# Reordering of the per-tile stages on the tensor, scalar and vector engines in the routed-expert loop

A Trainium2 kernel in raw Bass, reviewed for correctness before it was run.

## The reference

~~~python
import numpy as np
import jax
import jax.numpy as jnp
def _softmax(x, axis=-1):
    return jax.nn.softmax(x, axis=axis)
def _gelu(x):
    return jax.nn.gelu(x, approximate=True)
def _silu(x):
    return jax.nn.silu(x)
def _sigmoid(x):
    return jax.nn.sigmoid(x)
def _layernorm(x, axis=-1, eps=1e-05):
    m = jnp.mean(x, axis=axis, keepdims=True)
    v = jnp.var(x, axis=axis, keepdims=True)
    return (x - m) / jnp.sqrt(v + eps)
def _scatter_add(tgt, idx, src, axis=0):
    return tgt.at[idx].add(src)
def _segment_sum(src, seg, n):
    return jax.ops.segment_sum(src, seg, n)
kernel_name = 'mk_flamingo_gated_d1_seqx_r8_08fc00'
def setup_inputs(seed: int=0):
    np.random.seed(seed)
    _w = jnp.asarray
    def _rec_inputs():
        import jax
        import jax.numpy as jnp
        _rk = jax.random.key(seed)
        x = 7.22e-05 + 1 * jax.random.normal(jax.random.fold_in(_rk, 1), (64, 128, 128), jnp.float32)
        _lenS = 128 - jax.random.randint(jax.random.fold_in(_rk, 7), (64,), 0, max(1, 128 // 4) + 1, jnp.int32)
        _lenS2 = 77 - jax.random.randint(jax.random.fold_in(_rk, 8), (64,), 0, max(1, 77 // 4) + 1, jnp.int32)
        _ctx_768P = jax.random.normal(jax.random.fold_in(_rk, 11), (64, 16, 96), jnp.float32)
        _ctx_768c = jax.random.dirichlet(jax.random.fold_in(_rk, 511), 0.3 * jnp.ones((16,), jnp.float32), (64, 77))
        _ctx_768t = jnp.einsum('bsk,bkd->bsd', _ctx_768c, _ctx_768P)
        _ctx_768t = _ctx_768t * jax.lax.rsqrt(jnp.mean(jnp.square(_ctx_768t)) + 1e-12) * 0.953939
        ctx_768 = -0.000191848 + 0.999787 * (_ctx_768t + 0.3 * jax.random.normal(jax.random.fold_in(_rk, 611), (64, 77, 96), jnp.float32))
        _g = jax.random.normal(jax.random.fold_in(_rk, 9001), (2, 1), jnp.float32)
        _g = jnp.sign(_g) * jnp.maximum(jnp.abs(_g), 1.0) + (_g == 0) * 1.0
        g_xattn = _g[0]
        g_ffn = _g[1]
        return (x, ctx_768, g_xattn, g_ffn)
    x, ctx_768, g_xattn, g_ffn = _rec_inputs()
    def _L0_xattn_setup():
        import jax, jax.numpy as jnp
        import numpy as np
        NUM_HEADS = 16
        CLAMP = 10000.0
        key = jax.random.key(seed)
        ks = jax.random.split(key, 8)
        B, Nq, Nkv, Cq, Ckv = (4, 256, 256, 128, 96)
        s_q = 1.0 / np.sqrt(Cq)
        s_kv = 1.0 / np.sqrt(Ckv)
        return {'query': jax.random.normal(ks[0], (B, Nq, Cq), jnp.float32), 'key_value': jax.random.normal(ks[1], (B, Nkv, Ckv), jnp.float32), 'Wq': jax.random.normal(ks[2], (Cq, Cq), jnp.float32) * s_q, 'bq': jnp.zeros((Cq,), jnp.float32), 'Wk': jax.random.normal(ks[3], (Ckv, Cq), jnp.float32) * s_kv, 'bk': jnp.zeros((Cq,), jnp.float32), 'Wv': jax.random.normal(ks[4], (Ckv, Cq), jnp.float32) * s_kv, 'bv': jnp.zeros((Cq,), jnp.float32), 'Wo': jax.random.normal(ks[5], (Cq, Cq), jnp.float32) * s_q, 'bo': jnp.zeros((Cq,), jnp.float32)}
    _L0_xattn_all = _L0_xattn_setup()
    _L0_xattn_in = {k: v for k, v in _L0_xattn_all.items() if k in ('Wq', 'bq', 'Wk', 'bk', 'Wv', 'bv', 'Wo', 'bo')}
    del _L0_xattn_all
    def _L0_ffn_setup():
        import jax, jax.numpy as jnp
        import numpy as np
        TOPK = 4
        key = jax.random.key(seed)
        ks = jax.random.split(key, 9)
        B, T, D = (4, 256, 128)
        E, H = (32, 128)
        HS = H * TOPK
        s = lambda k, shape, fan: jax.random.normal(k, shape, dtype=jnp.float32) / np.sqrt(fan)
        return {'x': jax.random.normal(ks[0], (B, T, D), dtype=jnp.float32), 'router_w': s(ks[1], (E, D), D), 'router_bias': jnp.zeros((E,), dtype=jnp.float32), 'gate_w': s(ks[2], (E, H, D), D), 'up_w': s(ks[3], (E, H, D), D), 'down_w': s(ks[4], (E, D, H), H), 'sgate_w': s(ks[5], (HS, D), D), 'sup_w': s(ks[6], (HS, D), D), 'sdown_w': s(ks[7], (D, HS), HS)}
    _L0_ffn_all = _L0_ffn_setup()
    _L0_ffn_in = {k: v for k, v in _L0_ffn_all.items() if k in ('router_w', 'router_bias', 'gate_w', 'up_w', 'down_w', 'sgate_w', 'sup_w', 'sdown_w')}
    del _L0_ffn_all
    return {'x': x, 'ctx_768': ctx_768, 'g_xattn': g_xattn, 'g_ffn': g_ffn, 'L0_xattn_Wq': _L0_xattn_in['Wq'], 'L0_xattn_bq': _L0_xattn_in['bq'], 'L0_xattn_Wk': _L0_xattn_in['Wk'], 'L0_xattn_bk': _L0_xattn_in['bk'], 'L0_xattn_Wv': _L0_xattn_in['Wv'], 'L0_xattn_bv': _L0_xattn_in['bv'], 'L0_xattn_Wo': _L0_xattn_in['Wo'], 'L0_xattn_bo': _L0_xattn_in['bo'], 'L0_ffn_router_w': _L0_ffn_in['router_w'], 'L0_ffn_router_bias': _L0_ffn_in['router_bias'], 'L0_ffn_gate_w': _L0_ffn_in['gate_w'], 'L0_ffn_up_w': _L0_ffn_in['up_w'], 'L0_ffn_down_w': _L0_ffn_in['down_w'], 'L0_ffn_sgate_w': _L0_ffn_in['sgate_w'], 'L0_ffn_sup_w': _L0_ffn_in['sup_w'], 'L0_ffn_sdown_w': _L0_ffn_in['sdown_w']}
def reference(x, ctx_768, g_xattn, g_ffn, L0_xattn_Wq, L0_xattn_bq, L0_xattn_Wk, L0_xattn_bk, L0_xattn_Wv, L0_xattn_bv, L0_xattn_Wo, L0_xattn_bo, L0_ffn_router_w, L0_ffn_router_bias, L0_ffn_gate_w, L0_ffn_up_w, L0_ffn_down_w, L0_ffn_sgate_w, L0_ffn_sup_w, L0_ffn_sdown_w):
    import jax
    import jax.numpy as jnp
    def _L0_xattn_ref(query, key_value, Wq, bq, Wk, bk, Wv, bv, Wo, bo):
        import jax, jax.numpy as jnp
        import numpy as np
        NUM_HEADS = 16
        CLAMP = 10000.0
        B, Nq, Cq = query.shape
        Nkv = key_value.shape[1]
        H = NUM_HEADS
        D = Cq // H
        scale = D ** (-0.5)
        q = (query @ Wq + bq).reshape(B, Nq, H, D).transpose(0, 2, 1, 3)
        k = (key_value @ Wk + bk).reshape(B, Nkv, H, D).transpose(0, 2, 1, 3)
        v = (key_value @ Wv + bv).reshape(B, Nkv, H, D).transpose(0, 2, 1, 3)
        attn = jnp.einsum('bhqd,bhkd->bhqk', q, k) * scale
        attn = jnp.clip(attn, -CLAMP, CLAMP)
        attn = jax.nn.softmax(attn, axis=-1)
        attn = jnp.where(jnp.any(jnp.isnan(attn)), jnp.asarray(1.0 / Nkv, attn.dtype), attn)
        x = jnp.einsum('bhqk,bhkd->bqhd', attn, v).reshape(B, Nq, Cq)
        return x @ Wo + bo
    def _L0_ffn_ref(x, router_w, router_bias, gate_w, up_w, down_w, sgate_w, sup_w, sdown_w):
        import jax, jax.numpy as jnp
        import numpy as np
        TOPK = 4
        B, T, D = x.shape
        flat = x.reshape(B * T, D)
        logits = flat.astype(jnp.float32) @ router_w.T + router_bias
        scores = jax.nn.softmax(logits, axis=-1)
        topk_scores, topk_idx = jax.lax.top_k(scores, TOPK)
        topk_scores = topk_scores / jnp.clip(topk_scores.sum(axis=-1, keepdims=True), 1e-12, None)
        h = jax.nn.silu(jnp.einsum('nd,ehd->neh', flat, gate_w)) * jnp.einsum('nd,ehd->neh', flat, up_w)
        expert_out = jnp.einsum('neh,edh->ned', h, down_w)
        sel = jnp.take_along_axis(expert_out, topk_idx[:, :, None], axis=1)
        out = (sel * topk_scores.astype(flat.dtype)[:, :, None]).sum(axis=1)
        out = out + jax.nn.silu(flat @ sgate_w.T) * (flat @ sup_w.T) @ sdown_w.T
        return out.reshape(B, T, D)
    x = x + jnp.tanh(g_xattn[0]) * _L0_xattn_ref(_layernorm(x, axis=-1), ctx_768, L0_xattn_Wq, L0_xattn_bq, L0_xattn_Wk, L0_xattn_bk, L0_xattn_Wv, L0_xattn_bv, L0_xattn_Wo, L0_xattn_bo)
    x = x + jnp.tanh(g_ffn[0]) * _L0_ffn_ref(_layernorm(x, axis=-1), L0_ffn_router_w, L0_ffn_router_bias, L0_ffn_gate_w, L0_ffn_up_w, L0_ffn_down_w, L0_ffn_sgate_w, L0_ffn_sup_w, L0_ffn_sdown_w)
    return x
_drawn_inputs = setup_inputs
def setup_inputs(seed=0):
    import zlib
    import numpy as np
    out = dict(_drawn_inputs(seed))
    spreads = {'L0_xattn_bq': (0.0, 0.1),
     'L0_xattn_bk': (0.0, 0.1),
     'L0_xattn_bv': (0.0, 0.1),
     'L0_xattn_bo': (0.0, 0.1),
     'L0_ffn_router_bias': (0.0, 0.1)}
    factors = {}
    for name, (base, spread) in spreads.items():
        noise = np.random.default_rng([zlib.crc32(name.encode()), seed]).standard_normal(out[name].shape)
        drawn = base * np.exp(spread * noise) if base else spread * noise
        out[name] = jnp.asarray(drawn.astype(out[name].dtype))
    for name, factor in factors.items():
        out[name] = (out[name] * factor).astype(out[name].dtype)
    return out
~~~

## The kernel before

This version passed the check below.

Parts that the change does not touch are left out, as marked.

~~~python
from contextlib import ExitStack
import concourse.bass as bass
from concourse import mybir
F32 = mybir.dt.float32
BF16 = mybir.dt.bfloat16
U32 = mybir.dt.uint32
I32 = mybir.dt.int32
ALU = mybir.AluOpType
ACT = mybir.ActivationFunctionType
AX_X = mybir.AxisListType.X
B, T, D = 64, 128, 128
NKV, CKV = 77, 96
NH = 16
HD = D // NH
CLAMP = 10000.0
EPS = 1e-5
E, H = 32, 128
TOPK = 4
HS = 512
NS = HS // 128
TOKENS = B * T
CHUNKS = B // 4
ROW = D + 1
STRIDE = TOKENS + 128
DUMMY = E * STRIDE
XROWS = DUMMY + 128
TILES = 288
U3 = 8
TG = TILES // U3
PADS_SP = 20
NOWHERE = 1 << 20
C_ID, C_TRI, C_ONE, C_IOTA, C_EOFF, C_T, C_DEST, C_STEP, C_PADD, C_P, C_MASK, C_IND, C_END = (
    0, 128, 256, 384, 416, 448, 458, 462, 466, 467, 468, 472, 484)
W_Q, W_O, W_R, W_SG, W_SU, W_SD, W_END = 0, 128, 256, 288, 800, 1312, 1824
V_RB, V_BO, V_BQ, V_GX, V_GF, V_END = 0, 32, 160, 161, 162, 163
GH = 4
NG = NH // GH
GK = GH * NKV
CH = -(-GK // 128)
LASTCH = GK - 128 * (CH - 1)
FILLS = NG * CH // 4
GC = GH * HD + GH
GS = 4 * GC
PROBS = NG * GK + 128 * CH - GK
def build(nc, x, ctxT, wk, wv, wts, vecs, consts, gu, dn, out):
    x_rows = nc.dram_tensor("x_rows", (XROWS, ROW), F32).ap()
    y_rows = nc.dram_tensor("y_rows", (TOKENS * TOPK, D), F32).ap()
    row_dram = nc.dram_tensor("row_dram", (TG, U3), I32).ap()
    exp_dram = nc.dram_tensor("exp_dram", (TG, U3 + 2), I32).ap()
    with ExitStack() as stack:
        def sb(name, shape, dt=F32):
            return stack.enter_context(nc.sbuf_tensor(name, shape, dt))
        def sem(name):
            return stack.enter_context(nc.semaphore(name))
# ... lines 55 to 145 left out
        ps = stack.enter_context(nc.psum_tensor("ps", [128, 8, 512], F32))
# ... lines 147 to 157 left out
        S = {n: sem(n) for n in names.split()}
# ... lines 159 to 169 left out
        def need(eng, s, count):
            if not isinstance(count, int) or count > 0:
                eng.wait_ge(s, count)
        passed = sem("passed")
        def need_first(eng, s, count):
            need(eng, s, count)
            if not isinstance(count, int):
                eng.sem_inc(passed, 1)
        def pipeline(eng, step):
# ... lines 179 to 185 left out
        def upto(m, u, each, slots=2):
            return each * ((m - u) // slots) if isinstance(m, int) else each // slots * (m - u)
        def counts(eng, j, last=0, dma=False):
            per_body, each = (1, 16) if dma else (U3 // 4, 1)
            return [each * (per_body * j + k) if isinstance(j, int) else eng.snap(each * (per_body * j + k))
                    for k in range(last + 1)]
        def tile_done(eng, places, n, u):
            need(eng, places[u % len(places)], n[u // len(places) + 1])
# ... lines 194 to 199 left out
        def _(sp):
# ... lines 201 to 214 left out
            def step(i, u, has):
                if has(2) and not (isinstance(i, int) and i < 0):
                    need(sp, kv_p, i + 1)
                    sp.dma_start(ctx_sb[:, u, :], ctxT[:, bass.ds((i + 2) * NKV, NKV)]).then_inc(ctx_in[u], 16)
# ... lines 219 to 224 left out
            with sp.Fori(0, PADS_SP) as e:
                first = sp.value_load(basei[0:1, bass.ds(e, 1)], min_val=0, max_val=XROWS - 128)
                sp.dma_start(x_rows[bass.ds(first, 128), :], pad[:, :]).then_inc(t_padded, 16)
            sp.wait_ge(t_tab, 2)
            sp.dma_start(row_dram, tab_r[0:TG, :]).then_inc(t_store, 16)
# ... lines 230 to 238 left out
            def load_tiles(j):
                firsts = numbers(sp, rows_sb, j, U3, XROWS - 128)
                n = counts(sp, j - 1, U3 // 4) if not isinstance(j, int) or j else [0] * U3
                for u in range(U3):
                    tile_done(sp, didx_d, n, u)
# ... lines 244 to 269 left out
        def _(pool):
# ... lines 271 to 277 left out
            def step(i, u, has):
                o = 1 - u
                if isinstance(i, int) and i in (-2, 0, 2):
                    for q in {-2: (0,), 0: (1,), 2: (2, 3)}[i]:
                        pool.wait_ge(s_x[q], 16)
# ... lines 283 to 326 left out
        def _(act):
# ... lines 328 to 348 left out
                    p = prob[:, u, 2 * n * GK:2 * (n + 1) * GK]
                    need(act, diff_d, 2 * i + n + 1)
                    nc.scalar.activation(p, p, ACT.Relu, scale=-1.0).then_inc(relu_d, 1)
                def exp(n):
                    p = prob[:, u, 2 * n * GK:2 * (n + 1) * GK]
                    need(act, relu_d, 2 * i + n + 1)
                    nc.scalar.activation(p, p, ACT.Exp, scale=-1.0).then_inc(exp_d, 1)
                if has(-1):
                    fill(0)
                if has(1):
                    need(act, xnT_p, i + 2)
                    need(act, q_p, i)
                    nc.scalar.copy(xnT[:, o, :], ps_f[:, 0:T]).then_inc(xnT_d, 1)
                if has(-2):
                    need(act, oT_p, i - 1)
                    need(act, y_p, i - 2)
                    nc.scalar.copy(oT[:, :], ps_b[:, 0:T]).then_inc(oT_d, 1)
                if has(-3):
                    need(act, ntop_d, i - 2)
                    need(act, gate_d, i - 3)
                    nc.scalar.activation(e4[:, :], top[:, 0:TOPK], ACT.Exp, bias=ntop[:, :],
                                         accum_out=se4[:, :]).then_inc(e4_d, 1)
                if has(-1):
                    fill(1)
                if has(1):
                    need(act, q_p, i + 2)
                    need(act, s_p, 2 * i)
                    for g in range(NG):
                        c = slice(GH * HD * g, GH * HD * (g + 1))
                        r = nc.scalar.activation(qT[c, o, g, :], ps_f[c, 0:T], ACT.Identity, bias=bq_s[c, :],
                                                 scale=HD ** -0.5)
                    r.then_inc(q_d, 1)
                if has(0):
                    relu(0)
                if has(-1):
                    fill(2)
                if has(-2):
                    need(act, mv2_d, i - 1)
                    need(act, x2_d, i - 2)
                    nc.scalar.activation(lv2[:, :], mv2[:, 1:2], ACT.Ln, bias=eps[:, :]).then_inc(lv2_d, 1)
                    need(act, lv2_d, i - 1)
                    nc.scalar.activation(rs2[:, :], lv2[:, :], ACT.Exp, scale=-0.5).then_inc(rs2_d, 1)
                if has(0):
                    relu(1)
                if has(0):
                    exp(0)
                if has(1):
                    need(act, vt_p, i + 2)
                    need(act, pv_p, FILLS * i)
                    nc.scalar.copy(vt[:, o, 0:CH - 1, :, 0:GH * HD],
                                   ps_f[:, 0:(CH - 1) * D].rearrange("p (c g d) -> p c g d", c=CH - 1, g=NG)
                                   ).then_inc(vt_d, 1)
                    nc.scalar.copy(vt[0:LASTCH, o, CH - 1, :, 0:GH * HD],
                                   ps_f[0:LASTCH, (CH - 1) * D:CH * D].rearrange("p (g d) -> p g d", g=NG)
                                   ).then_inc(vt_d, 1)
                if has(-2):
                    need(act, x2T_p, i - 1)
                    need(act, lg_p, i - 2)
                    nc.scalar.copy(x2T[:, :], ps_b[:, 0:T]).then_inc(x2T_d, 1)
                    nc.scalar.copy(x2T_all[:, bass.ds((i - 2) * T, T)], ps_b[:, 0:T]).then_inc(x2Ta_d, 1)
                if has(0):
                    exp(1)
            pipeline(act, step)
            nc.scalar.preload_act_table(ACT.Silu)
            def evac(n, u):
                tile_done(act, xT_p, n, u)
                nc.scalar.copy(xT[:, u % 2, :], bank[u % 2][:, 0:128]).then_inc(xT_d[u % 4], 1)
            def silu(n, u):
                tile_done(act, gu_p, n, u)
                nc.scalar.activation(sg[:, u % 2, :], bank[2 + u % 2][:, 0:H], ACT.Silu).then_inc(sg_d[u % 4], 1)
            def h_turned(n, u):
                tile_done(act, hT_p, n, u)
                nc.scalar.copy(hT[:, u % 2, :], bank[4 + u % 2][:, 0:128]).then_inc(hT_d[u % 4], 1)
            def body(j, first=False, last=False):
                n = counts(act, j, U3 // 4 + 1)
                for u in range(U3):
                    silu(n, u)
                    if not (last and u >= U3 - 2):
                        evac(n, u + 2)
                    if not (first and u == 0):
                        h_turned(n, u - 1)
            for u in range(2):
                evac(counts(act, 0, 1), u)
            body(0, first=True)
            with act.Fori(1, TG - 1) as j:
                body(j)
            body(TG - 1, last=True)
            h_turned(counts(act, TG - 1, U3 // 4), U3 - 1)
            def ssilu(n, u):
                need(act, sg_p, 2 * n + 1)
                need(act, hs_d, n - 1)
                nc.scalar.activation(ssg[:, u % 2, :], bank[u % 2][:, :], ACT.Silu).then_inc(ssg_d, 1)
            for n in range(4):
                ssilu(n, n)
            with act.Fori(1, B // 4) as j:
                for u in range(4):
                    ssilu(4 * j + u, u)
        @block.vector
        def _(dve):
            nc.vector.memset(prob[:, :, NG * GK:PROBS], 0.0).then_inc(s_zero, 1)
            nc.vector.memzero(vt[:, :, :, :, :]).then_inc(s_zero, 1)
            nc.vector.memzero(qT[:, :, :, :]).then_inc(s_zero, 1)
            nc.vector.memset(eps[:, :], EPS).then_inc(s_eps, 1)
            dve.wait_ge(s_cst, 16)
            nc.vector.tensor_copy(tri[:, :], cst[:, C_TRI:C_TRI + 128]).then_inc(s_tri, 1)
            nc.vector.tensor_copy(ones[:, :], cst[:, C_ONE:C_ONE + 128]).then_inc(s_tri, 1)
            nc.vector.tensor_copy(base[:, 0, :], cst[:, C_EOFF:C_EOFF + E]).then_inc(s_base0, 1)
            dve.wait_ge(s_zero, 3)
            for n in range(2):
                for g in range(NG):
                    r = nc.vector.tensor_copy(vt[:, n, :, g, GH * HD:GC],
                                              cst[:, C_IND:C_IND + CH * GH].rearrange("p (c a) -> p c a", c=CH))
            r.then_inc(s_zero, 1)
            dve.wait_ge(s_vec, 16)
            dve.wait_ge(s_tg, 1)
            nc.vector.tensor_scalar(bias2[:, :], vec[:, V_BO:V_BO + D], tg[:, 0:1], None, ALU.mult).then_inc(s_b2g, 1)
            dve.wait_ge(s_base0, 1)
            mask = cst[:, C_MASK:C_MASK + GH].unsqueeze(1).unsqueeze(3).broadcast_to([128, 2, GH, NKV])
            def step(i, u, has):
                o = 1 - u
                if isinstance(i, int) and i in (-2, 0, 2):
                    for q in {-2: (0,), 0: (1,), 2: (2, 3)}[i]:
                        dve.wait_ge(s_x[q], 16)
                if has(-2):
                    m = i - 2
                    ov = ps[:, 5:7, :].rearrange("p b n -> p (b n)")[:, 0:NG * GS].rearrange(
                        "p (g c) -> p g c", c=GS)
                    need(dve, pv_p, FILLS * (m + 1))
                    nc.vector.reciprocal(rden[:, :].rearrange("p (g a) -> p g a", a=GH),
                                         ov[:, :, GH * HD:GC]).then_inc(rden_d, 1)
                if has(2):
                    m = i + 2
                    nc.vector.bn_stats(st1[:, u, :], x_all[:, bass.ds(m * D, D)]).then_inc(st1_d, 1)
                if has(-2):
                    need(dve, rden_d, i - 1)
                    need(dve, oT_p, i - 2)
                    nc.vector.tensor_tensor(
                        o_sb[:, :].rearrange("p (g a d) -> p g a d", a=GH, d=HD),
                        ov[:, :, 0:GH * HD].rearrange("p g (a d) -> p g a d", a=GH),
                        rden[:, :].rearrange("p (g a) -> p g a", a=GH).unsqueeze(3).broadcast_to([128, NG, GH, HD]),
                        ALU.mult).then_inc(on_d, 1)
                if has(2):
                    need(dve, xn_d, i + 1)
                    need_first(dve, st1_d, i + 3)
                    nc.vector.bn_aggr(mv1[:, u, :], st1[:, u, :]).then_inc(mv1_d, 1)
                def maxima(n):
                    need(dve, s_p, 2 * i + n + 1)
                    nc.vector.reduce_max(mx[:, 2 * GH * n:2 * GH * (n + 1)].rearrange("p (g a) -> p g a", a=GH),
                                         ps[:, 2 * n:2 * n + 2, 0:GK].rearrange("p g (a k) -> p g a k", k=NKV),
                                         AX_X).then_inc(mx_d, 1)
                if has(0):
                    maxima(0)
                if has(1):
                    m = i + 1
                    need(dve, kv_p, m + 1)
                    need(dve, vt_p, m - 1)
                    nc.vector.tensor_tensor(
                        kvbd[:, o, :, :, :],
# ... lines 507 to 560 left out
                if has(-2):
                    need_first(dve, st2_d, i - 1)
                    nc.vector.bn_aggr(mv2[:, :], st2[:, :]).then_inc(mv2_d, 1)
                if has(0):
                    difference(1)
                if has(-3):
                    m, v = i - 3, o
                    need(dve, pos_d, m + 1)
                    nc.vector.tensor_tensor(prod[:, :, :], onehot[:, :, :],
                                            pos[:, :].unsqueeze(1).broadcast_to([128, TOPK, E]),
                                            ALU.mult).then_inc(prod_d, 1)
                if has(-2):
                    m = i - 2
                    need(dve, rs2_d, m + 1)
                    need(dve, sent[u], upto(m, u, 64))
                    nc.vector.tensor_scalar(payload[:, u, :, 0:D], xi.unsqueeze(1).broadcast_to([128, TOPK, D]),
                                            mv2[:, 0:1], rs2[:, :], ALU.subtract, ALU.mult).then_inc(x2_d, 1)
                if has(-3):
                    m, v = i - 3, o
                    need(dve, prod_d, m + 1)
                    nc.vector.reduce_sum(slotf[:, :], prod[:, :, :], AX_X).then_inc(slotf_d, 1)
                    need(dve, e4_d, m + 1)
                    nc.vector.reciprocal(rse4[:, :], se4[:, :]).then_inc(rse_d, 1)
                    need(dve, slotf_d, m + 1)
                    nc.vector.tensor_copy(slot[:, v, :], slotf[:, :]).then_inc(slot_d, 1)
                    need(dve, rse_d, m + 1)
                    nc.vector.tensor_scalar(gates[:, bass.ds(m * TOPK, TOPK)], e4[:, :], rse4[:, :], tg[:, 1:2],
                                            ALU.mult, ALU.mult).then_inc(gate_d, 1)
            pipeline(dve, step)
            steps = [0]
            def link(ins):
                steps[0] += 1
                ins.then_inc(t_step, 1)
                dve.wait_ge(t_step, steps[0])
            last = base[:, B % 2, :]
            dve.wait_ge(base_d, B)
            nc.vector.tensor_copy(basei[:, :], base[0:1, B % 2, :]).then_inc(t_basei, 1)
            nc.vector.tensor_scalar(padidx[:, :], last, cst[:, C_P:C_P + 1], None, ALU.add).then_inc(t_padidx, 1)
            link(nc.vector.tensor_tensor(cnt[:, :], last, cst[:, C_EOFF:C_EOFF + E], ALU.subtract))
            link(nc.vector.tensor_scalar(cnti[:, :], cnt[:, :], 127.0, None, ALU.add))
            link(nc.vector.tensor_single_scalar(ntilei[:, :], cnti[:, :], 7, ALU.logical_shift_right))
            link(nc.vector.tensor_copy(ntile[:, :], ntilei[:, :]))
            link(nc.vector.tensor_tensor_scan(ends[:, :], cst[:, C_ONE:C_ONE + E], ntile[:, :], 0.0,
                                              ALU.mult, ALU.add))
            link(nc.vector.tensor_tensor(starts[:, :], ends[:, :], ntile[:, :], ALU.subtract))
            link(nc.vector.scalar_tensor_tensor(out=adj[:, :], in0=starts[:, :], scalar=-128.0,
                                                in1=cst[:, C_EOFF:C_EOFF + E], op0=ALU.mult, op1=ALU.add))
            tnum = cst[:, C_T:C_T + U3 + 2]
            wide = [128, U3 + 2, E]
            link(nc.vector.tensor_tensor(past[:, :, :], tnum.unsqueeze(2).broadcast_to(wide),
                                         ends[:, :].unsqueeze(1).broadcast_to(wide), ALU.is_ge))
            link(nc.vector.reduce_sum(et[:, :], past[:, :, :], AX_X))
            nc.vector.tensor_scalar(tab_e[:, :], et[:, :], float(E - 1), None, ALU.min).then_inc(t_tab, 1)
            half = [128, U3, E]
            link(nc.vector.tensor_scalar(valid[:, :], et[:, 2:], float(E), None, ALU.is_lt))
            link(nc.vector.tensor_tensor(oht[:, :, :], iota.unsqueeze(1).broadcast_to(half),
                                         et[:, 2:].unsqueeze(2).broadcast_to(half), ALU.is_equal))
            link(nc.vector.tensor_tensor(past[:, 0:U3, :], oht[:, :, :],
                                         adj[:, :].unsqueeze(1).broadcast_to(half), ALU.mult))
            link(nc.vector.reduce_sum(srow[:, :], past[:, 0:U3, :], AX_X))
            link(nc.vector.tensor_scalar(trow[:, :], tnum[:, 2:], 128.0, float(-DUMMY), ALU.mult, ALU.add))
            link(nc.vector.tensor_tensor(row2[:, :], trow[:, :], valid[:, :], ALU.mult))
            link(nc.vector.tensor_tensor(trow[:, :], row2[:, :], srow[:, :], ALU.add))
            nc.vector.tensor_scalar(tab_r[:, :], trow[:, :], float(DUMMY), None, ALU.add).then_inc(t_tab, 1)
            def hidden(n, u):
                tile_done(dve, sg_d, n, u)
                nc.vector.tensor_tensor(h[:, u % 2, :], sg[:, u % 2, :], bank[2 + u % 2][:, H:2 * H],
                                        ALU.mult).then_inc(h_d[u % 4], 1)
            def take_dest(n16, u):
                tile_done(dve, y_sent, n16, u - U3)
                nc.vector.tensor_copy(didx[:, u:u + 1], xin[:, u, D:ROW].bitcast(U32)).then_inc(didx_d[u % 4], 1)
            def result(n, u):
                tile_done(dve, dn_p, n, u)
                nc.vector.tensor_copy(y_sb[:, u % U3, :], bank[6 + u % 2][:, 0:D]).then_inc(y_d[u % 4], 1)
            def body(j, first=False):
                n, n16 = counts(dve, j, U3 // 4), counts(dve, j, dma=True)
                for u in range(U3):
                    if not (first and u < 2):
                        result(n, u - 2)
                    hidden(n, u)
                    take_dest(n16, u)
            body(0, first=True)
            with dve.Fori(1, TG) as j:
                body(j)
            for u in range(2):
                result(counts(dve, TG), u - 2)
            def shared_hidden(n, u):
                need(dve, ssg_d, n + 1)
                need(dve, sg_p, 2 * n + 2)
                need(dve, sy_p, 4 * (n - 1))
                nc.vector.tensor_tensor(hs[:, u % 2, :], ssg[:, u % 2, :], bank[2 + u % 2][:, :],
                                        ALU.mult).then_inc(hs_d, 1)
            def take(c, v):
                need(dve, out_sent[v], 8 * (c - v))
                for q in range(4):
                    need(dve, sy_p, 16 * c + 12 + q + 1)
                    nc.vector.scalar_tensor_tensor(out=acc[:, v, 0, q, :], in0=bank[4 + q][:, 0:D],
                                                   scalar=tg[:, 1:2], in1=x_all[:, bass.ds((4 * c + q) * D, D)],
                                                   op0=ALU.mult, op1=ALU.add).then_inc(take_d, 1)
            def combine(c, v, k):
                if k == 0:
                    need(dve, yld_in[v], 8 * (c - v) + 16)
                    need(dve, take_d, 4 * c + 4)
                else:
                    need(dve, acc_d, 4 * (TOPK * c + k))
                for q in range(4):
                    nc.vector.scalar_tensor_tensor(out=acc[:, v, (k + 1) % 2, q, :], in0=yld[:, v, q, k, :],
                                                   scalar=gates[:, bass.ds((4 * c + q) * TOPK + k, 1)],
                                                   in1=acc[:, v, k % 2, q, :], op0=ALU.mult,
                                                   op1=ALU.add).then_inc(acc_d, 1)
            for n in range(4):
                shared_hidden(n, n)
            for v in range(2):
                dve.wait_ge(yld_in[v], 16)
            def chunk(c, v):
                for u in range(4):
                    shared_hidden(4 * c + u, u)
                    if u == 0:
                        take(c - 1, 1 - v)
                    combine(c - 1, 1 - v, u)
            chunk(1, 1)
            chunk(2, 0)
            with dve.Fori(1, CHUNKS // 2 - 1) as j:
                chunk(2 * j + 1, 1)
                chunk(2 * j + 2, 0)
            chunk(CHUNKS - 1, 1)
            take(CHUNKS - 1, 1)
            for k in range(TOPK):
                combine(CHUNKS - 1, 1, k)
        @block.tensor
        def _(pe):
            pe.wait_ge(s_cst, 16)
            pe.wait_ge(s_w, 16)
            pe.wait_ge(s_wkv, 32)
            pe.wait_ge(s_vec, 16)
            pe.wait_ge(s_tri, 2)
            pe.wait_ge(s_zero, 4)
            def step(i, u, has):
                o = 1 - u
                def turn(f):
                    m = i - 1
                    need(pe, exp_d, 2 * m + (1 if f == 0 else 2))
                    need(pe, pt_d, FILLS * m + f)
                    for n in range(4):
                        g, c = divmod(4 * f + n, CH)
                        at = g * GK + 128 * c
                        r = nc.tensor.transpose(ps_p[:, n * T:(n + 1) * T], prob[:, o, at:at + 128], ident)
                    r.then_inc(pt_p, 1)
                def context(f):
                    m = i - 1
                    need(pe, pt_d, FILLS * m + f + 1)
                    if f == 0:
                        need(pe, vt_d, 2 * (m + 1))
                        need(pe, on_d, m)
                    for n in range(4):
                        g, c = divmod(4 * f + n, CH)
                        near = min(max(g - 1, 0), NG - 3)
                        at = g * GS - (g - near) * GC
# ... lines 719 to 735 left out
                for g in range(NG):
                    if g == 2:
                        keys_values()
                    if g == 2 and has(-3):
                        need(pe, x2Ta_d, i - 2)
                        nc.tensor.matmul(ps_b[:, 0:E], x2T[:, :], w[:, W_R:W_R + E], start=True,
                                         stop=True).then_inc(lg_p, 1)
                    if g == 2 and has(-1):
                        turn(0)
                    if g == 2 and has(0):
                        need(pe, diff_d, 2 * i)
                    if has(0):
                        r = nc.tensor.matmul(bank[g][:, 0:GK], qT[:, u, g, :],
                                             kvbd[:, u, 0, :, :].rearrange("p a k -> p (a k)"), start=True, stop=True)
                        if g % 2:
                            r.then_inc(s_p, 1)
                if has(1):
                    need(pe, kv_d, i + 2)
                    need(pe, xn_d, i + 2)
                    nc.tensor.transpose(ps_f[:, 0:T], xn[:, o, :], ident).then_inc(xnT_p, 1)
                if has(-2):
                    need(pe, on_d, i - 1)
                    need(pe, lg_d, i - 2)
                    nc.tensor.transpose(ps_b[:, 0:T], o_sb[:, :], ident).then_inc(oT_p, 1)
                if has(-1):
                    turn(1)
                if has(1):
                    need(pe, xnT_d, i + 2)
                    nc.tensor.matmul(ps_f[:, 0:T], w[:, W_Q:W_Q + D], xnT[:, o, :], start=True,
                                     stop=True).then_inc(q_p, 1)
                if has(-2):
                    need(pe, oT_d, i - 1)
                    nc.tensor.matmul(ps_b[:, 0:D], oT[:, :], w[:, W_O:W_O + D], start=True, stop=True).then_inc(y_p, 1)
                if has(-1):
                    context(0)
                if has(-3):
                    m = i - 3
                    need(pe, oh_d, m + 1)
                    need(pe, x1_d, m + 2 if has(-2) else 0)
                    for n, lhs in enumerate((tri, ones)):
                        for k in range(TOPK):
                            r = nc.tensor.matmul(ps_b[:, n * E:(n + 1) * E], lhs[:, :], onehot[:, k, :],
                                                 start=k == 0, stop=k == TOPK - 1)
                    r.then_inc(pre_p, 1)
                if has(-1):
                    turn(2)
                if has(1):
                    need(pe, q_d, i + 2)
                    for c in range(CH):
                        n = min(128, GK - 128 * c)
                        r = nc.tensor.transpose(
                            ps_f[0:n, c * D:(c + 1) * D],
                            kvbd[:, o, 1, :, :].rearrange("p a k -> p (a k)")[:, 128 * c:128 * c + n], ident)
                    r.then_inc(vt_p, 1)
                if has(-1):
                    context(1)
                if has(-1):
                    context(2)
                if has(-2):
                    need(pe, x2_d, i - 1)
                    need(pe, base_d, i - 2)
                    nc.tensor.transpose(ps_b[:, 0:T], payload[:, u, 0, 0:D], ident).then_inc(x2T_p, 1)
            pipeline(pe, step)
            pe.wait_ge(s_moe, 32)
            pe.wait_ge(t_load, 32)
            def turn_x(n16, u):
                tile_done(pe, xin_in, n16, u)
                nc.tensor.transpose(bank[u % 2][:, 0:128], xin[:, u % U3, 0:D], ident).then_inc(xT_p[u % 4], 1)
            def gate_up(n, u, e):
                tile_done(pe, xT_d, n, u)
                nc.tensor.matmul(bank[2 + u % 2][:, 0:2 * H], xT[:, u % 2, :], w_gu[:, bass.ds(e * (2 * H), 2 * H)],
                                 start=True, stop=True).then_inc(gu_p[u % 4], 1)
            def turn_h(n, u):
                tile_done(pe, h_d, n, u)
                nc.tensor.transpose(bank[4 + u % 2][:, 0:128], h[:, u % 2, :], ident).then_inc(hT_p[u % 4], 1)
            def down(n, u, e):
                tile_done(pe, hT_d, n, u)
                nc.tensor.matmul(bank[6 + u % 2][:, 0:D], hT[:, u % 2, :], w_dn[:, bass.ds(e * D, D)], start=True,
                                 stop=True).then_inc(dn_p[u % 4], 1)
            def tiles(j, first=False, last=False):
                es = numbers(pe, exps_sb, j, U3 + 2, E - 1)
                n, n16 = counts(pe, j, U3 // 4), counts(pe, j, 2, dma=True)
                for u in range(U3):
                    gate_up(n, u, es[u + 2])
                    if not (first and u < 2):
                        down(n, u - 2, es[u])
                    if not (last and u >= U3 - 2):
                        turn_x(n16, u + 2)
                    if not (first and u == 0):
                        turn_h(n, u - 1)
                return es
            for u in range(2):
                turn_x(counts(pe, 0, 1, dma=True), u)
            tiles(0, first=True)
            with pe.Fori(1, TG - 1) as j:
                tiles(j)
            es = tiles(TG - 1, last=True)
            n = counts(pe, TG - 1, U3 // 4)
            turn_h(n, U3 - 1)
            down(n, U3 - 2, es[U3])
            down(n, U3 - 1, es[U3 + 1])
            for u in range(4):
                pe.wait_ge(y_d[u], TILES // 4)
            pe.wait_ge(x2Ta_d, B)
            def shared_up(c, n, u):
                need(pe, ssg_d, n - 1)
                need(pe, hs_d, n - 1)
                for which, (at, bk) in enumerate(((W_SG, u % 2), (W_SU, 2 + u % 2))):
                    nc.tensor.matmul(bank[bk][:, :], w[:, at + 128 * u:at + 128 * (u + 1)],
                                     x2T_all[:, bass.ds(c * 512, 512)], start=True, stop=True).then_inc(sg_p, 1)
            def shared_down(n, u):
                need(pe, hs_d, n + 1)
                for q in range(4):
                    if u == 0:
                        need(pe, take_d, n - 4 + q + 1)
                    nc.tensor.matmul(bank[4 + q][:, 0:D], hs[:, u % 2, q * 128:(q + 1) * 128],
                                     w[:, W_SD + 128 * u:W_SD + 128 * (u + 1)], start=u == 0,
                                     stop=u == NS - 1).then_inc(sy_p, 1)
            shared_up(0, 0, 0)
            for u in range(1, 4):
                shared_up(0, u, u)
                shared_down(u - 1, u - 1)
            with pe.Fori(1, B // 4) as c:
                for u in range(4):
                    shared_up(c, 4 * c + u, u)
                    shared_down(4 * c + u - 1, (u - 1) % 4)
            shared_down(B - 1, 3)
def kernel(**inp):
    import numpy as np
    import concourse.bacc as bacc
    from concourse.bass_utils import run_bass_kernel_spmd as run
    def arr(name):
        return np.asarray(inp[name])
    def rep(v):
        return np.broadcast_to(v, (128, v.size))
    p = np.arange(128)
    f = np.float32
    consts = np.zeros((128, C_END), f)
    consts[:, C_ID:C_ID + 128] = np.eye(128, dtype=f)
    consts[:, C_TRI:C_TRI + 128] = (p[:, None] < p[None, :])
    consts[:, C_ONE:C_ONE + 128] = 1
    consts[:, C_IOTA:C_IOTA + E] = np.arange(E)
    consts[:, C_EOFF:C_EOFF + E] = np.arange(E) * STRIDE
    consts[:, C_T:C_T + U3 + 2] = U3 * p[:, None] + np.arange(-2, U3)
    consts[:, C_DEST:C_DEST + TOPK] = p[:, None] * TOPK + np.arange(TOPK)
    consts[:, C_STEP:C_STEP + TOPK] = T * TOPK
    consts[:, C_PADD] = NOWHERE
    consts[:, C_P] = p
    consts[:, C_MASK:C_MASK + GH] = (p[:, None] // HD % GH == np.arange(GH))
    row = p[:, None] + 128 * np.arange(CH)
    consts[:, C_IND:C_IND + CH * GH] = (row[:, :, None] // NKV == np.arange(GH)).reshape(128, -1)
    sd = arr("L0_ffn_sdown_w").T.reshape(NS, 128, D).transpose(1, 0, 2).reshape(128, HS)
    wts = np.concatenate([arr("L0_xattn_Wq"), arr("L0_xattn_Wo"), arr("L0_ffn_router_w").T,
                          arr("L0_ffn_sgate_w").T, arr("L0_ffn_sup_w").T, sd], axis=1)
    vecs = np.concatenate([rep(arr("L0_ffn_router_bias")), rep(arr("L0_xattn_bo")),
                           arr("L0_xattn_bq")[:, None], rep(arr("g_xattn")), rep(arr("g_ffn"))], axis=1)
    ctxT = np.ones((CKV + 1, B * NKV), f)
    ctxT[:CKV] = arr("ctx_768").transpose(2, 0, 1).reshape(CKV, B * NKV)
    wk, wv = (np.concatenate([arr("L0_xattn_W" + c), arr("L0_xattn_b" + c)[None, :]]) for c in "kv")
    gu = np.concatenate([arr("L0_ffn_gate_w"), arr("L0_ffn_up_w")], axis=1).transpose(2, 0, 1).reshape(D, E * 2 * H)
    dn = arr("L0_ffn_down_w").transpose(2, 0, 1).reshape(H, E * D)
    ins = {
        "x": arr("x"),
        "ctxT": ctxT, "wk": wk, "wv": wv,
        "wts": wts, "vecs": vecs, "consts": consts, "gu": gu, "dn": dn,
    }
    ins = {k: np.ascontiguousarray(v) for k, v in ins.items()}
    nc = bacc.Bacc("TRN2", target_bir_lowering=False, num_devices=1)
    aps = [nc.dram_tensor(f"in_{k}", v.shape, mybir.dt.from_np(v.dtype), kind="ExternalInput").ap()
           for k, v in ins.items()]
    out = nc.dram_tensor("out", (B, T, D), F32, kind="ExternalOutput").ap()
# ... lines 907 to 910 left out
~~~

## The change

The expert phase runs 288 tiles as a software pipeline over PE, ACT and DVE: input transpose, gate/up product, SiLU, gating, hidden transpose, down projection and evacuation. The change puts the stages on the critical chain first in each trip. PE turns the hidden tile before loading new input and running the older down projection, ACT copies the turned hidden tile before the next input tile, and DVE computes `hidden` before it evacuates an older `result`. Buffers, semaphores and counts stay as they were, so the same arithmetic should run with shorter waits between engines.

~~~diff
--- before.py
+++ after.py
@@ -422,12 +422,12 @@
             def body(j, first=False, last=False):
                 n = counts(act, j, U3 // 4 + 1)
                 for u in range(U3):
                     silu(n, u)
+                    if not (first and u == 0):
+                        h_turned(n, u - 1)
                     if not (last and u >= U3 - 2):
                         evac(n, u + 2)
-                    if not (first and u == 0):
-                        h_turned(n, u - 1)
             for u in range(2):
                 evac(counts(act, 0, 1), u)
             body(0, first=True)
             with act.Fori(1, TG - 1) as j:
@@ -634,12 +634,12 @@
                 nc.vector.tensor_copy(y_sb[:, u % U3, :], bank[6 + u % 2][:, 0:D]).then_inc(y_d[u % 4], 1)
             def body(j, first=False):
                 n, n16 = counts(dve, j, U3 // 4), counts(dve, j, dma=True)
                 for u in range(U3):
+                    hidden(n, u)
+                    take_dest(n16, u)
                     if not (first and u < 2):
                         result(n, u - 2)
-                    hidden(n, u)
-                    take_dest(n16, u)
             body(0, first=True)
             with dve.Fori(1, TG) as j:
                 body(j)
             for u in range(2):
@@ -816,14 +816,14 @@
                 es = numbers(pe, exps_sb, j, U3 + 2, E - 1)
                 n, n16 = counts(pe, j, U3 // 4), counts(pe, j, 2, dma=True)
                 for u in range(U3):
                     gate_up(n, u, es[u + 2])
+                    if not (first and u == 0):
+                        turn_h(n, u - 1)
+                    if not (last and u >= U3 - 2):
+                        turn_x(n16, u + 2)
                     if not (first and u < 2):
                         down(n, u - 2, es[u])
-                    if not (last and u >= U3 - 2):
-                        turn_x(n16, u + 2)
-                    if not (first and u == 0):
-                        turn_h(n, u - 1)
                 return es
             for u in range(2):
                 turn_x(counts(pe, 0, 1, dma=True), u)
             tiles(0, first=True)
~~~

## The check

The check is the build for the chip, then a run in the instruction-level simulator with its race detector on. The run must end, and the outputs must be finite and agree with the reference within bounds. The ways it can end:

A. it passes
B. a data race: two accesses to the same memory (SBUF, PSUM or DRAM) that nothing orders, a PSUM bank conflict among them
C. a semaphore race: a wait that different increments can meet, or an increment or clear that is not ordered with a wait and can change what the wait sees
D. deadlock or hang: instructions wait on each other for ever, whether the build finds the cycle, the simulator stops, or the run times out
E. NaN or inf turns up in an output or on the way
F. wrong values: finite, but they differ from the reference by more than the check allows
G. a read of memory that was never written or still holds another tile's data, or an access out of bounds
H. the build refuses the kernel: no space, an operand or instruction that the hardware rules do not allow, or a check of the builder such as low-precision accumulation
I. the chip stops the program with an error

## The review, before the run

Tiles are numbered t = 8j + u. New orders in trip t:
- PE: `gate_up(t)`, `turn_h(t-1)`, `turn_x(t+2)`, `down(t-2)`.
- ACT: `silu(t)`, `h_turned(t-1)`, `evac(t+2)`.
- DVE: `hidden(t)`, `take_dest(t)`, `result(t-2)`.

The semaphores state that a producer is done. Nearly every reuse of a buffer rests on program order plus some other wait, so each one must be rechecked.

**Safe**
- Banks 0/1: `turn_x(t+2)` follows `gate_up(t)`, which waited for `xT_d` of t, so `evac(t)` has read the bank.
- `xT`: `evac(t+2)` waits for `turn_x(t+2)`, which PE issues after `gate_up(t)`.
- Banks 2/3 and `sg`: before `gate_up(t)`, PE ran `turn_h(t-2)`, which waited for `h_d` of t-2. Both `silu(t-2)` and `hidden(t-2)` are then done.
- `h`: `hidden(t)` depends through `sg_d` and `gu_p` on `gate_up(t)`, which follows `turn_h(t-2)`.
- Banks 4/5: `turn_h(t-1)` follows `down(t-3)` of the trip before, which waited for `hT_d` of t-3.
- `hT`: `h_turned(t-1)` waits for `turn_h(t-1)`, which follows `down(t-3)`.
- `y_sb`, `didx`: `take_dest(t)` waits for `y_sent` of t-8, and `result(t)` still comes two trips later.
- `xin`: `take_dest(t)` still follows `hidden(t)`, whose waits imply `turn_x(t)`.
- Counts: no increment is added or lost. `tile_done` asks for 2j + u//4 + 1 on four places, and u = -1 or -2 gives 2j, the previous body's last count.
- Deadlock: each wait names an earlier trip or an earlier stage of the same trip. `turn_h(t-1)` needs `hidden(t-1)`, which sits behind `result(t-4)`, which needs `down(t-4)` from PE trip t-2. No cycle.
- Shapes, dtypes, operands and arithmetic are unchanged.

**Doubtful: banks 6/7**
`down(t-2)` overwrites the bank that `result(t-4)` reads, and `down` waits only for `hT_d`.

In the old order DVE ran `result(t-4)` before `hidden(t-2)`, so the wait for `h_d` of t-2 inside `turn_h(t-2)` covered the read. Now `result(t-4)` comes after `hidden(t-2)`, and the first later `h_d` increment is that of t-1. The steady state survives because PE now runs `turn_h(t-1)` before `down(t-2)`. The first body holds too: `down(2)` at u = 4 follows `turn_h(3)`, and `hidden(3)` follows `result(0)`.

The drain after the last body was not changed:

`turn_h(n, U3 - 1)`
`down(n, U3 - 2, es[U3])`
`down(n, U3 - 1, es[U3 + 1])`

- `down(6)` (tile 286, bank 6) needs `result(4)`, from DVE trip 6. `turn_h(7)` waits for `hidden(7)` from trip 7, so it is covered.
- `down(7)` (tile 287, bank 7) needs `result(5)` (tile 285, bank 7). DVE trip 7 is now `hidden(7)`, `take_dest(7)`, `result(5)`. The latest DVE event PE has seen is `h_d` of tile 7, which precedes that read. Covering it would take `h_d` of a tile 8, which does not exist.

No other route supplies the order. `hT_d` of tile 7 goes back through ACT and `hT_p` to the same `h_d`. The `pe.wait_ge(y_d[u], TILES // 4)` loop comes after both downs. SP and Pool send PE nothing more in the last body.

So the PE write of `bank[7][:, 0:D]` and the DVE read in `result` are unordered. The Trainium skill's PSUM page says the hardware does not arbitrate when two engines meet on one bank and quadrant. In time the read probably finishes first, because the write still waits for a transpose and an ACT copy. Values may therefore be right, but a detector that follows waits sees no edge.

The place deserving least trust is the final `down(n, U3 - 1, es[U3 + 1])`.

Chances: A 9, B 85, C 2, D 1, E 0.5, F 1.5, G 0.5, H 0.5, I 0.

Forecast: B.

## The result

The version failed with a data race.

~~~text
PsumBankConflict: PSUM bank conflict (core 0): PE WRITE(ps) and the earlier DVE READ(ps) both use PSUM bank 7, partitions 0-31, and nothing orders them: the earlier instruction is DVE instruction #2626 and engine PE is only synchronized with DVE instructions through #2624. Two engines may not access one 2048-byte PSUM bank within the same 32-partition quadrant at the same time, reads included and whether or not their bytes overlap (here partitions 0-127 on DVE and 0-127 on PE): the bank is one single-ported RAM per partition and the hardware does not arbitrate. On trn2 the NEFF runs to completion and NRT reports TRAINIUM_NC_ERROR_TYPE_PSUM_COLLISION (NRT_EXEC_COMPLETED_WITH_ERR, code 1004), a colliding read can return corrupted data and a colliding Activation or DVE write is mostly dropped; measured for every pairing of a PE write, an Activation read or write and a DVE read or write in one block, clean across quadrants and across banks. Order the two with a semaphore wait, or put them on different banks. (neuron-cc's scheduler fences such pairs, in a pass concourse does not run; Tile serializes the accesses to each PSUM bank.)
Prior Instruction I-2769 : DVE TensorCopy wait:S[dn_p1]>=R[DVE_tmp_2744] out=[dt.float32@y_sb_set+640:[[1024, 128], [1, 128]]] in=[dt.float32@ps_set+3584:[[4096, 128], [1, 128]]]  update:S[y_d1]++1
Current Instruction I-4989 :  PE Matmult out=[dt.float32@ps_set+3584:[[4096, 128], [1, 128]]] in=[dt.float32@w_dn_set:R[PE_tmp_4987][[4096, 128], [1, 128]], dt.float32@hT_set+128:[[256, 128], [1, 128]]] start_tensor_calc=True stop_tensor_calc=True tile_size=(128, 128) tile_position=(0, 0)  update:S[dn_p3]++1
  Fi
~~~

## The repair

A later version passed the same check. Against the failing version:

~~~diff
--- before.py
+++ after.py
@@ -827,18 +827,19 @@
             for u in range(2):
                 turn_x(counts(pe, 0, 1, dma=True), u)
             tiles(0, first=True)
             with pe.Fori(1, TG - 1) as j:
                 tiles(j)
             es = tiles(TG - 1, last=True)
             n = counts(pe, TG - 1, U3 // 4)
             turn_h(n, U3 - 1)
             down(n, U3 - 2, es[U3])
+            tile_done(pe, y_d, n, U3 - 3)
             down(n, U3 - 1, es[U3 + 1])
             for u in range(4):
                 pe.wait_ge(y_d[u], TILES // 4)
             pe.wait_ge(x2Ta_d, B)
             def shared_up(c, n, u):
                 need(pe, ssg_d, n - 1)
                 need(pe, hs_d, n - 1)
                 for which, (at, bk) in enumerate(((W_SG, u % 2), (W_SU, 2 + u % 2))):
                     nc.tensor.matmul(bank[bk][:, :], w[:, at + 128 * u:at + 128 * (u + 1)],
~~~

## Why

**The fault.** The DVE body now runs `hidden(n, u)` and `take_dest(n16, u)` before `result(n, u - 2)`. The lines after PE's last body still rely on the old order:

`turn_h(n, U3 - 1)`
`down(n, U3 - 2, es[U3])`
`down(n, U3 - 1, es[U3 + 1])`

The last body has j = TG - 1 = 35, so its eight tiles are 280 to 287. `down` writes `bank[6 + u % 2]` and `result` reads the same bank. The tile with u = 7 (287) therefore takes over bank 7 from the tile with u = 5 (285). `down` itself waits only on `hT_d`. Nothing in it asks whether `result` has read the bank.

**How the order used to arise.** In the version before, DVE trip u = 7 ran `result(5)`, then `hidden(7)`. PE's `turn_h(n, U3 - 1)` waits for `h_d` of u = 7, so passing that wait proved `result(5)` done. After the change the same trip runs `hidden(7)`, `take_dest(7)`, `result(5)`, and the same wait proves only what precedes `hidden(7)`.

**Why no other wait helps.** `result(5)` needs `dn_p` from `down(5)`, which PE issues last in trip u = 7 of the last body. No wait that PE passed earlier can stand for `result(5)`. Between `down(5)` and `down(7)` PE waits on three things:
- `h_d` of u = 7, in `turn_h`;
- `hT_d` of u = 6;
- `hT_d` of u = 7, which comes back through ACT to the same `h_d`.

None of them follows `result(5)`.

**The message fits.** The DVE TensorCopy writes `y_sb_set+640`, which is slot 5, reads `ps_set+3584`, which is 7 × 512 and so bank 7, and increments `y_d1`, which is 5 % 4. The matmul reads `hT_set+128` and increments `dn_p3`, so its u is 3, 7 or -1. In a body the u = -1 call follows `turn_h(0)` and the u = 3 call follows `turn_h(4)`; `hidden(0)` and `hidden(4)` both come after the previous body's `result(5)`, so those calls are ordered. The tail call is left. The tool says PE is synchronized through #2624 while the read is #2626. That is the distance from `hidden` over `take_dest` to `result`.

**Why the bodies hold.** In a body PE now runs `turn_h(t-1)` before `down(t-2)`. The `h_d` of t-1 comes from DVE trip t-1, after `result(t-4)` in trip t-2. The tail's `down(6)` is covered in the same way: `hidden(7)` follows `result(4)`. Only the final `down` has no later `hidden` to lean on.

**The repair.** One line is added: `tile_done(pe, y_d, n, U3 - 3)`. With u = 5 it waits on `y_d[1]` for `n[2]`, which is 2 × 35 + 2 = 72. `y_d[1]` rises twice per body, at u = 1 and u = 5, over 36 bodies, so the 72nd increment belongs to `result` of tile 285. The wait stands directly before the matmul that overwrites the bank. It therefore creates the missing order and does not merely quiet the detector. It adds no cycle, because `result(5)` needs only `down(5)` and earlier work, all issued by PE before the wait.

The three reordered bodies stay as they were and the later version passes, so the reordering inside the loops needed no change. The ACT reordering has no part in the fault.

**Not settled.** The log does not show whether the failing version's output values would have been right, as the detector stopped it first.

## On a chip

The fault could do harm on a chip if the two accesses met in time: the Trainium skill's PSUM page says the hardware does not arbitrate one bank and quadrant between two engines, raises a collision error with which the run completes, and can return wrong data to the reader. Whether they would meet is not shown. The matmul still waits for the hidden tile's transpose and ACT copy, which makes an overlap less likely but guarantees nothing.

## The review in hindsight

The review was right about the kind of failure, the bank, the two tiles and the line. The deciding step was to treat the steady state and the drain apart: after showing that `turn_h(t-1)` now covers `result(t-4)` in a body, it asked which event would cover tile 287 and found that it "would take `h_d` of a tile 8, which does not exist."

One supporting sentence is looser than the code. "SP and Pool send PE nothing more in the last body" is not accurate: `turn_x(n16, u + 2)` still runs for u = 0 to 5 of the last body and waits on `xin_in`. The conclusion stands for a better reason. `result(5)` depends on `down(5)`, which PE issues after all of those waits, so none of them can order the read.

## What to carry to other kernels

When stages of a software pipeline are reordered, list for each reused bank or buffer the wait that proves its last reader done, and check whether that proof came from program order on the reader's engine. Then redo the check for the prologue and the drain separately. A body may be covered by an event of the following tile, and in the drain that tile does not exist. Where the proof is gone, wait on the reader's own semaphore at the count of the tile that last held the bank, as the repair does with `y_d`, and check that the new wait closes no cycle.
